# A change to a kernel

A Trainium2 kernel in raw Bass. Each change is traced through the code before it is run; then its result is given, and at the end why.

## The inputs

From the reference program:

~~~python
kernel_name = 'mk_adaln_attn_ffn_d2_seqx_r4_0cb072'
~~~

The reference program's inputs, by name, type and shape:

~~~text
x: float32 [8, 512, 256]
condB_tauraws: float32 [8]
cond_256: float32 [8, 64]
condB_bn2: float32 [8]
cond_1024: float32 [8, 256]
itok_B_0_7: int32 [8]
itok_B_0_6: int32 [8]
L0_cond_tau_ctx: float32 []
L0_cond_Wg: float32 [256, 512]
L0_cond_bg: float32 [256]
L0_cond_Wn1: float32 [64, 256]
L0_cond_bn1: float32 [64]
L0_cond_Wsoma: float32 [256, 256]
L0_cond_bsoma: float32 [256]
L0_cond_Wtemp: float32 [256, 256]
L0_cond_btemp: float32 [256]
L0_cond_Wout: float32 [256, 256]
L0_cond_gamma: float32 [256]
L0_cond_beta: float32 [256]
L0_attn_W_in: float32 [1024, 256]
L0_attn_conv_w: float32 [512, 1, 4]
L0_attn_conv_b: float32 [512]
L0_attn_W_x: float32 [96, 512]
L0_attn_W_dt: float32 [512, 64]
L0_attn_b_dt: float32 [512]
L0_attn_A_raw: float32 [16, 512]
L0_attn_D: float32 [512]
L0_attn_W_out: float32 [256, 512]
L0_cond2_weight: float32 [8, 256, 256]
L0_cond2_bias: float32 [8, 256]
L0_ffn_Wg: float32 [256, 8]
L0_ffn_bg: float32 [8]
L0_ffn_W1: float32 [8, 256, 512]
L0_ffn_b1: float32 [8, 512]
L0_ffn_W2: float32 [8, 512, 256]
L0_ffn_b2: float32 [8, 256]
L1_cond_wi: float32 [1024, 256]
L1_cond_wo: float32 [256, 1024]
L1_cond_common_wi_a: float32 [16, 256]
L1_cond_common_wi_b: float32 [1024, 16]
L1_cond_common_wo_a: float32 [16, 1024]
L1_cond_common_wo_b: float32 [256, 16]
L1_cond_experts_wi_a: float32 [8, 16, 256]
L1_cond_experts_wi_b: float32 [8, 1024, 16]
L1_cond_experts_wo_a: float32 [8, 16, 1024]
L1_cond_experts_wo_b: float32 [8, 256, 16]
L1_attn_Wq: float32 [512, 256]
L1_attn_Wk: float32 [512, 256]
L1_attn_Wv: float32 [2048, 256]
L1_cond2_down_w: float32 [8, 256, 128]
L1_cond2_down_b: float32 [8, 128]
L1_cond2_up_w: float32 [8, 128, 256]
L1_cond2_up_b: float32 [8, 256]
L1_cond2_ln_g: float32 [8, 256]
L1_cond2_ln_b: float32 [8, 256]
L1_ffn_Wg: float32 [256, 32]
L1_ffn_W1: float32 [32, 256, 128]
L1_ffn_W2: float32 [32, 128, 256]
L1_ffn_W3: float32 [32, 256, 128]
L1_ffn_Ws1: float32 [256, 256]
L1_ffn_Ws2: float32 [256, 256]
L1_ffn_Ws3: float32 [256, 256]
~~~

## The kernel

This version passes the check below. Parts that the changes do not touch are left out, as marked.

~~~python
from contextlib import ExitStack
import numpy as np
import concourse.bass as bass
from concourse import mybir
F32 = mybir.dt.float32
BF16 = mybir.dt.bfloat16
I32 = mybir.dt.int32
ALU = mybir.AluOpType
ACT = mybir.ActivationFunctionType
X = mybir.AxisListType.X
P = 128
B = 8
T = 512
TT = T // P
D = 256
# ... lines 16 to 28 left out
E1, K1, H1 = 32, 4, 128
ES = 2
N = B * T
CAP = 4 * (B * T * K1) // E1
EPS = 1e-5
EARLY = 16
# ... lines 35 to 40 stand in the diff
    def __init__(self, experts, chosen, most):
        self.E, self.K = experts, chosen
        self.cap = most
        self.region = most + P
        tiles = N * chosen // P + experts
        self.tiles = (tiles + 3) // 4 * 4
        self.spare = experts * self.region
        self.none = self.spare + self.tiles * P
        self.places = self.none + P * TT * K1
M0 = Mixture(E0, K0, N)
M1 = Mixture(E1, K1, CAP)
class Tensors:
    pass
class Chain:
    def __init__(self, eng, sem):
        self.eng, self.sem, self.n = eng, sem, 0
    def step(self, ins):
        ins.then_inc(self.sem, 1)
        self.n += 1
    def all_but(self, k):
        if self.n > k:
            self.eng.wait_ge(self.sem, self.n - k)
    def link(self, ins):
        self.step(ins)
        self.eng.wait_ge(self.sem, self.n)
def build(nc, a, out):
    with ExitStack() as ctx:
        uses = {}
        def sb(name, shape, dt=F32, scope=ctx):
            uses[name] = uses.get(name, 0) + 1
            return scope.enter_context(nc.sbuf_tensor(f"{name}_{uses[name]}", shape, dt))
        sems = []
        def sem(name, scope=ctx):
            s = scope.enter_context(nc.semaphore(name))
            sems.append(s)
            return s
        ps = ctx.enter_context(nc.psum_tensor("ps", [P, 8, 512], F32))
        ident = sb("ident", [P, P])
# ... lines 79 to 84 left out
        zeros = sb("zeros", [P, D])
        off = sb("off", [P, E0 + E1])
        steps = sb("steps", [P, N // P])
        tile_no = sb("tile_no", [P, -(-M1.tiles // P)])
        own = sb("own", [P, TT, K1])
        slot = sb("slot", [P, TT, K1])
        new_slot = sb("new_slot", [P, TT, K1], I32)
        new_pl = sb("new_pl", [P, TT, K1], I32)
        carry = sb("carry", [P, E1])
        x = sb("x", [P, DC, T])
# ... lines 95 to 101 stand in the diff
            return nc.dram_tensor(name, shape, dt).ap()
        for M, n in ((M0, "0"), (M1, "1")):
            M.sorted = dram("sorted" + n, [M.places, D])
            M.list = dram("list" + n, [M.places, 1], I32)
            M.slots = dram("slots" + n, [N * M.K + M.places, D])
            M.weight = dram("weight" + n, [B + 1, P, TT * M.K])
        x1d = dram("x1d", [B, P, DC, T])
        modd = dram("modd", [NTR, T])
        bcd = dram("bcd", [2, 2 * NS, T])
        resd = dram("resd", [B, P, TT, D])
        def number_slots(pool, M):
            return pool.iota(slot[:, :, :], pattern=[[P * M.K, TT], [1, K1]], base=0, channel_multiplier=M.K,
# ... lines 114 to 116 left out
        with ExitStack() as st:
            nowhere = [sb("nowhere", [P, M.places // P], I32, scope=st) for M in (M0, M1)]
            with nc.Block() as block:
                @block.gpsimd
                def _(pool):
                    pool.memset(zeros[:], 0.0).then_inc(masks, 1)
                    for M, t in ((M0, nowhere[0]), (M1, nowhere[1])):
                        F = M.places // P
                        pool.iota(t[:, :], pattern=[[1, F]], base=N * M.K, channel_multiplier=F).then_inc(masks, 1)
# ... lines 126 to 134 left out
                    pool.iota(off[:, 0:E0], pattern=[[M0.region, E0]], base=-1, channel_multiplier=0, **small).then_inc(masks, 1)
                    pool.iota(off[:, E0:], pattern=[[M1.region, E1]], base=-1, channel_multiplier=0, **small).then_inc(masks, 1)
                    pool.iota(steps[:, :], pattern=[[P, N // P]], base=0, channel_multiplier=0, **small).then_inc(masks, 1)
                    pool.iota(tile_no[:, :], pattern=[[P, -(-M1.tiles // P)]], base=0, channel_multiplier=1, **small).then_inc(masks, 1)
                    pool.iota(own[:, :, :], base=0, **pairs, **small).then_inc(masks, 1)
                    number_slots(pool, M0).then_inc(masks, 1)
                @block.sync
                def _(sp):
                    sp.wait_ge(masks, 3)
                    for M, t in ((M0, nowhere[0]), (M1, nowhere[1])):
                        sp.dma_start(M.list.rearrange("(p f) o -> p (f o)", p=P), t[:, :]).then_inc(scratch, 16)
                        sp.dma_start(M.sorted[M.spare:M.spare + P, :], zeros[:, :]).then_inc(scratch, 16)
                    for q in range(TT * K0):
                        sp.dma_start(M0.slots[N * K0 + P * q:N * K0 + P * (q + 1), :], zeros[:, :]).then_inc(scratch, 16)
                    sp.dma_start(M0.weight[B], zeros[:, 0:TT * K0]).then_inc(scratch, 16)
                    sp.wait_ge(scratch, (5 + TT * K0) * 16)
        def load_first(st):
            def sb(name, shape, dt=F32):
                return st.enter_context(nc.sbuf_tensor("w_" + name, shape, dt))
# ... lines 154 to 185 left out
            with nc.Block() as block:
                @block.sync
                def _(sp):
                    for t, name in loads:
                        sp.dma_start(t if isinstance(t, bass.AP) else t[:], a[name]).then_inc(ld, 16)
# ... lines 191 to 236 left out
        def load_second(st):
            def sb(name, shape, dt=F32):
                return st.enter_context(nc.sbuf_tensor("w_" + name, shape, dt))
# ... lines 240 to 242 left out
            Wg1 = sb("Wg1", [P, DC, E1])
# ... lines 244 to 246 left out
            Wsh = sb("Wsh", [P, ES, 2 * DC * H1 + D])
            ld = sem("second_weights_loaded")
            clear = sem("second_padding_cleared")
            with nc.Block() as block:
                @block.gpsimd
                def _(pool):
                    pool.memset(carry[:], 0.0).then_inc(clear, 1)
                    number_slots(pool, M1).then_inc(clear, 1)
                @block.sync
                def _(sp):
                    for t, name in ((wi, "wi"), (wo, "wo"), (Wg1, "Wg1"),
                                    (Wq, "Wq"), (Wk, "Wk"), (Wv, "Wv"), (Wsh, "Wsh")):
                        sp.dma_start(t if isinstance(t, bass.AP) else t[:], a[name]).then_inc(ld, 16)
            return wi, wo, Lr, Wg1, Wq, Wk, Wv, Wsh, ld
        for M, n in ((M0, "first"), (M1, "second")):
# ... lines 262 to 267 stand in the diff
        z_slots = sem("slots_cleared")
        first_sem = len(sems)
        r_lg, r_st, r_ex, r_sel, r_cum = (sem("route_" + n) for n in ("logits", "dve_step", "exp", "selected", "counted"))
# ... lines 271 to 279 stand in the diff
        c_in, c_ctx = sem("cond_x_loaded", stage), sem("cond_context_ready", stage)
        c_h1, c_md, c_soma, c_gate, c_tg, c_out, c_var = (
            sem("cond_" + n, stage) for n in ("hidden_product", "mod_product", "soma_product", "gate_product",
# ... lines 283 to 307 left out
        f_id, f_w, f_y, f_ya = (sem("subject_" + n, stage) for n in ("loaded", "weights", "product", "ready"))
        def product(pe, dst, pairs, done=None):
            for i, (lhsT, rhs) in enumerate(pairs):
                last = pe.matmul(dst, lhsT, rhs, start=(i == 0), stop=(i == len(pairs) - 1))
            if done is not None:
                last.then_inc(done, 1)
        def choose(dve, ch, gate_exp, logits, probs, tmp, srt, small, E, K, k=0):
# ... lines 315 to 325 left out
            kth = srt[:, :, K - 1:K].to_broadcast([P, TT, E])
            ch.link(dve.tensor_tensor(tmp[:, 0], probs, kth, ALU.is_gt))
            ch.link(dve.tensor_tensor(tmp[:, 1], probs, kth, ALU.is_equal))
            ch.link(dve.tensor_reduce(small[:, 2, :], tmp[:, 0], X, ALU.add))
            for t in range(TT):
# ... lines 331 to 337 stand in the diff
            for t in range(TT):
# ... lines 339 to 349 stand in the diff
                                      ALU.is_le))
            ch.link(dve.tensor_tensor(tmp[:, 1], tmp[:, 1], tmp[:, 2], ALU.mult))
            ch.link(dve.tensor_tensor(tmp[:, 0], tmp[:, 0], tmp[:, 1], ALU.add))
        def route_tensors(M, st):
            E, K = M.E, M.K
# ... lines 355 to 362 left out
            v.pl = sb("pl", [P, TT, K], scope=st)
            v.pw = sb("pw", [P, TT, K], scope=st)
            v.rows = sb("rows", [P, TT, D], scope=st)
            return v
        def route_logits(pe, M, bank, src, Wr):
            for t in range(TT):
                product(pe, ps[:, bank, t * M.E:(t + 1) * M.E], [(src[:, k, t * P:(t + 1) * P], Wr[:, k, :])
                                                                 for k in range(DC)], r_lg)
        def turn(pe, bank, src, done):
            for t in range(TT):
                for j in range(DC):
                    pe.transpose(ps[:, bank + t // 2, (t % 2) * D + j * P:(t % 2) * D + (j + 1) * P],
                                 src[:, j, t * P:(t + 1) * P], ident[:, :]).then_inc(done, 1)
        def halves(bank):
            return ps[:, bank, :].rearrange("p (t d) -> p t d", t=2)
        def count_choices(pe, M, v, bank, k=0):
            E = M.E
            pe.wait_ge(r_sel, k + 1)
            pe.matmul(ps[:, bank, 0:TT * E], tri_b[:, :], v.chosen[:, :, :].rearrange("p t e -> p (t e)"),
                      start=True, stop=False)
            for q in range(1, TT):
                pe.matmul(ps[:, bank, q * E:TT * E], ones_b[:, :],
                          v.chosen[:, 0:TT - q, :].rearrange("p t e -> p (t e)"), start=False, stop=(q == TT - 1))
            product(pe, ps[:, bank, TT * E:(TT + 1) * E],
                    [(ones_b[:, :], v.chosen[:, q, :]) for q in range(TT)], r_cum)
        def select(dve, ch, M, v, bank, bias=None, k=0):
            E, K = M.E, M.K
            dve.wait_ge(r_lg, TT * (k + 1))
            logits = ps[:, bank, 0:TT * E].rearrange("p (t e) -> p t e", t=TT)
            if bias is not None:
                ch.link(dve.tensor_tensor(v.lg[:, :, :], logits, bias.unsqueeze(1).to_broadcast([P, TT, E]), ALU.add))
                logits = v.lg[:, :, :]
            choose(dve, ch, r_ex, logits, v.pb[:, :, :], v.tmp, v.srt, v.small, E, K, k)
            finish_choice(dve, ch, v.tmp, v.small, E, K)
            ch.link(dve.tensor_copy(v.chosen[:, :, :], v.tmp[:, 0]))
            dve.tensor_tensor(v.wgt[:, :, :], v.tmp[:, 0], v.pb[:, :, :], ALU.mult).then_inc(r_sel, 1)
# ... lines 399 to 404 left out
        def place_pairs(dve, ch, M, v, bank, limit=False, k=0):
            E, K = M.E, M.K
            base = off[:, 0:E0] if M is M0 else off[:, E0:]
            pb, wgt, tmp, srt, small, pl, pw = v.pb, v.wgt, v.tmp, v.srt, v.small, v.pl, v.pw
            dve.wait_ge(r_cum, k + 1)
            counts = ps[:, bank, 0:TT * E].rearrange("p (t e) -> p t e", t=TT)
            ch.link(dve.tensor_tensor(tmp[:, 1], counts,
                                      carry[:, 0:E].unsqueeze(1).to_broadcast([P, TT, E]), ALU.add))
            ch.step(dve.tensor_tensor(carry[:, 0:E], carry[:, 0:E], ps[:, bank, TT * E:(TT + 1) * E], ALU.add))
            if limit:
                ch.link(dve.tensor_scalar(tmp[:, 2], tmp[:, 1], float(M.cap), None, ALU.is_le))
                ch.link(dve.tensor_tensor(tmp[:, 0], tmp[:, 0], tmp[:, 2], ALU.mult))
                ch.link(dve.tensor_tensor(wgt[:, :, :], wgt[:, :, :], tmp[:, 2], ALU.mult))
            ch.link(dve.tensor_tensor(tmp[:, 1], tmp[:, 1], base.unsqueeze(1).to_broadcast([P, TT, E]),
                                      ALU.add))
            ch.link(dve.tensor_scalar(tmp[:, 1], tmp[:, 1], -1.0, float(M.none), ALU.mult, ALU.add))
            ch.link(dve.tensor_tensor(tmp[:, 1], tmp[:, 1], tmp[:, 0], ALU.mult))
            for t in range(TT):
                ch.step(dve.max(srt[:, t, :], tmp[:, 1, t, :]))
            ch.all_but(0)
            ch.link(dve.tensor_scalar(pl[:, :, :], srt[:, :, 0:K], -1.0, float(M.none), ALU.mult, ALU.add))
            dve.tensor_copy(new_slot[:, :, :], slot[:, :, :]).then_inc(r_pl, 1)
            ch.link(dve.scalar_tensor_tensor(out=pw[:, :, :], in0=pl[:, :, :], scalar=float(M.none),
                                             in1=own[:, :, 0:K], op0=ALU.is_equal, op1=ALU.mult))
            dve.tensor_tensor(new_pl[:, :, 0:K], pl[:, :, :], pw[:, :, :], ALU.add).then_inc(r_pl, 1)
            dve.wait_ge(r_pl, (2 + K) * k + 1)
            ch.step(dve.tensor_scalar(slot[:, :, :], slot[:, :, :], float(T * K), None, ALU.add))
            for i in range(K):
                ch.link(dve.tensor_tensor(tmp[:, 2], tmp[:, 1], srt[:, :, i:i + 1].to_broadcast([P, TT, E]),
                                          ALU.is_equal))
                ch.link(dve.tensor_tensor(tmp[:, 2], tmp[:, 2], wgt[:, :, :], ALU.mult))
                dve.tensor_reduce(pw[:, :, i], tmp[:, 2], X, ALU.add).then_inc(r_pl, 1)
                dve.wait_ge(r_pl, (2 + K) * k + i + 3)
        def store_weights(sp, b, M, v, k=0):
            sp.wait_ge(r_pl, (2 + M.K) * (k + 1))
            sp.dma_start(M.weight[b], v.pw[:, :, :].rearrange("p t k -> p (t k)")).then_inc(r_out, 16)
# ... lines 441 to 450 left out
        def second_pe(pe, v, part):
            if part == 0:
                route_logits(pe, M1, 7, ya, Wg1)
                turn(pe, 4, ya, r_tr)
            elif part == 1:
                pe.wait_ge(r_ra, 1)
                pe.wait_ge(r_rd, 1)
                shared_up(pe, 0)
            elif part == 2:
                pe.wait_ge(r_ex, 1)
                shared_up(pe, 1)
            elif part == 3:
                pe.wait_ge(h_hh, 1)
                turn(pe, 4, xa, h_xt)
            elif part == 4:
                pe.wait_ge(h_hh, ES)
                count_choices(pe, M1, v, 7)
            else:
                pe.wait_ge(h_st, 2)
                for t in range(TT):
                    product(pe, ps[:, 4 + t // 2, (t % 2) * D:(t % 2 + 1) * D],
                            [(v.hh[:, e, t * P:(t + 1) * P], Wsh[:, e, 2 * DC * H1:]) for e in range(ES)], h_dn)
        def second_act(act, v, part):
            if part == 0:
                act.wait_ge(r_ex, 1)
                act.activation(v.pb[:, :, :], v.pb[:, :, :], ACT.Exp).then_inc(r_ex, 1)
                act.wait_ge(r_tr, TT * DC)
                act.activation(v.rows[:, 0:2, :], halves(4), ACT.Copy).then_inc(r_ra, 1)
                act.activation(v.rows[:, 2:4, :], halves(5), ACT.Copy).then_inc(r_rd, 1)
            elif part <= ES:
                e = part - 1
                act.wait_ge(h_up, 2 * e + 1)
                act.activation(v.si[:, e, :], ps[:, 4 + 2 * e, :], ACT.Silu).then_inc(h_si, 1)
            else:
                act.wait_ge(h_xt, TT * DC)
                for i in range(2):
                    act.activation(v.res[:, 2 * i:2 * i + 2, :], halves(4 + i), ACT.Copy).then_inc(h_st, 1)
# ... lines 488 to 498 stand in the diff
                                  ALU.add).then_inc(h_acc, 1)
        def second_store(sp, b, v):
            store_weights(sp, b, M1, v)
# ... lines 502 to 504 left out
        def route_second_last(b, loads):
            with ExitStack() as st:
                v = second_tensors(st)
                m = table_tensors(M1, st)
# ... lines 509 to 532 stand in the diff
                product(pe, ps[:, 4 + j, :], [(ws[:, k * D + j * P:k * D + (j + 1) * P], xm[:, k, :]) for k in range(DC)],
                        f_y)
        def subject_bias(act, ys, k=0):
# ... lines 536 to 539 left out
        def route_pe(pe, n, v, k=0):
            if n == 3:
                subject_product(pe)
            elif n == 4:
                pe.wait_ge(f_ya, DC * (k + 1))
                route_logits(pe, M0, 4, v.ys, Wg0)
# ... lines 546 to 548 left out
            elif n == 7:
                pe.wait_ge(r_ra, k + 1)
                count_choices(pe, M0, v, 4, k)
        def route_act(act, n, v, k=0):
# ... lines 553 to 557 left out
            elif n == 6:
                if k:
                    act.wait_ge(M0.listed, 32 * TT * M0.K * k)
                act.wait_ge(r_tr, TT * DC * (k + 1))
                act.activation(v.rows[:, 0:2, :], halves(4), ACT.Copy).then_inc(r_ra, 1)
                act.activation(v.rows[:, 2:4, :], halves(5), ACT.Copy).then_inc(r_rd, 1)
        def route_dve(dve, n, v, ch, k=0):
# ... lines 565 to 568 left out
            elif n == 8:
                if k:
                    dve.wait_ge(r_out, 32 * k)
                    dve.wait_ge(M0.listed, 32 * TT * M0.K * k)
# ... lines 573 to 638 left out
        def cond_act(act, n, c, k):
# ... lines 640 to 655 left out
            elif n == 6:
                act.wait_ge(c_sum, NTR * (k + 1))
                for j in range(DC):
                    act.activation(c.tempo[:, j, :], ps[:, 6 + j, :], ACT.Copy).then_inc(c_tempo, 1)
# ... lines 660 to 662 left out
            elif n == 7:
                for j in range(DC):
                    act.wait_ge(c_out, DC * k + j + 1)
                    act.activation(c.oc[:, j, :], ps[:, 6 + j, :], ACT.Copy).then_inc(c_oc, 1)
# ... lines 667 to 720 left out
        def ahead_pe(pe, n, m, k):
            if n == 8:
                pe.wait_ge(c_y, DC * (k + 1))
                if k >= 2:
                    pe.wait_ge(r_pl, (2 + M0.K) * (k - 2) + 1)
# ... lines 726 to 744 left out
        def ahead_act(act, n, m, c, k):
            if n == 8:
                for j in range(JI):
                    act.wait_ge(m_x, JI * k + j + 1)
                    act.activation(m.xs[:, j, :], ps[:, 4 + j, :], ACT.Copy).then_inc(m_tap, 1)
# ... lines 750 to 753 left out
            elif n == 11:
                act.wait_ge(m_dt, k + 1)
                act.activation(dts[:, :], ps[0:DTR, 4, :], ACT.Copy).then_inc(m_dts, 1)
                act.wait_ge(m_bc, k + 1)
                act.wait_ge(c_mst, 16 * (k + 1))
                act.activation(c.small[:, :], ps[0:2 * NS, 5, :], ACT.Copy).then_inc(m_bcr, 1)
# ... lines 760 to 775 left out
        def spread_row(sp, m, b, which, n):
            dst, done = (m.bb, s_bl) if which == 0 else (m.cb, s_cl)
            sp.dma_start(dst[:, n % 2, :], bcd[b % 2, NS * which + n].partition_broadcast(P)).then_inc(done[n % 2], 16)
# ... lines 779 to 797 left out
        def table_tensors(M, st):
# ... lines 799 to 803 left out
            m.G = -(-M.tiles // P)
            m.le = sb("le", [P, m.G, M.E], scope=st)
            m.ti = sb("ti", [P, 3, m.G], scope=st)
            return m
        def tile_table(dve, M, m):
            E, NT, J = M.E, M.tiles, M.cap // P
            base = off[:, 0:E0] if M is M0 else off[:, E0:]
            cmpn, nt, ends, pend, le, ti = m.cmpn, m.nt, m.ends, m.pend, m.le, m.ti
            ch = Chain(dve, t_st)
            ch.link(dve.scalar_tensor_tensor(out=pend[:, :], in0=carry[:, 0:E], scalar=float(M.cap), in1=base,
                                             op0=ALU.min, op1=ALU.add))
            ch.link(dve.tensor_scalar(pend[:, :], pend[:, :], 1.0, None, ALU.add))
            dve.tensor_copy(tab_p[:, 0:E], pend[0:1, :]).then_inc(t_tb, 1)
# ... lines 817 to 820 left out
            tile = tile_no[:, 0:m.G]
            shape = [P, m.G, E]
            ch.link(dve.tensor_tensor(le[:, :, :], ends[:, :].unsqueeze(1).to_broadcast(shape),
                                      tile.unsqueeze(2).to_broadcast(shape), ALU.is_le))
            ch.link(dve.tensor_reduce(ti[:, 0, :], le[:, :, :], X, ALU.add))
            ch.link(dve.tensor_tensor(le[:, :, :], le[:, :, :], nt[:, :].unsqueeze(1).to_broadcast(shape), ALU.mult))
# ... lines 827 to 852 stand in the diff
                v = route_tensors(M, st)
                v.ys = sb("ys", [P, DC, T], scope=st)
                m = table_tensors(M, st)
                with nc.Block() as block:
                    @block.sync
# ... lines 858 to 870 stand in the diff
                            route_pe(pe, n, v)
                        turn_table(pe, m)
                    @block.scalar
# ... lines 874 to 879 stand in the diff
                        for n in range(9):
                            route_dve(dve, n, v, rt)
                        rt.all_but(0)
                        tile_table(dve, M, m)
        def mixers(m):
            v, c = m.v, m.c
            last = NS * B
            def behind(b):
                return b - 1 if 1 <= b < B else None
            def next_up(b):
                return b + 1 if b + 1 < B else None
            with nc.Block() as block:
                @block.sync
                def _(sp):
                    def load_subject(k):
# ... lines 895 to 901 left out
                        subject = sp.value_load(ids[0:1, 0:1], min_val=0, max_val=7)
# ... lines 903 to 917 left out
                    for b in range(B):
                        k, kc = behind(b), next_up(b)
                        for n in range(NS):
                            N = NS * b + n
# ... lines 922 to 929 left out
                            if n == 10 and b + 2 < B:
# ... lines 931 to 941 left out
                            if n == 9 and k is not None:
                                store_weights(sp, k, M0, v, k)
                            sp.dma_start(M1.slots[P * N:P * (N + 1), :], zeros[:, :]).then_inc(z_slots, 16)
                            if n == 13 and kc is not None:
                                store_rows_bc(sp, c, kc)
                    load_subject(B - 1)
                    sp.wait_ge(f_w, 16 * B)
                    sp.wait_ge(z_slots, 16 * last)
                @block.gpsimd
# ... lines 951 to 957 stand in the diff
                        pe.wait_ge(s_pd, N + 1)
                        for j in range(JI):
                            ins = pe.matmul(ps[:, j, :], ident[:, :], m.hs[:, N % 3, j, :], start=False,
# ... lines 961 to 965 left out
                    def gate_products(k):
                        pe.wait_ge(m_pre, JI * (k + 1))
                        for j in range(JI):
                            product(pe, ps[:, 4 + j, :], [(Win[:, i, DI + j * P:DI + (j + 1) * P], y[:, i, :])
                                                          for i in range(DC)], m_z)
                    def out_product():
                        for j in range(DC):
                            product(pe, ps[:, 4 + j, :], [(Wo[:, i, j * P:(j + 1) * P], v.go[:, i, :])
# ... lines 974 to 978 left out
                    for b in range(B):
# ... lines 980 to 1001 left out
                    pe.wait_ge(s_y, JI * B)
# ... lines 1003 to 1036 left out
                def _(dve):
# ... lines 1038 to 1074 left out
                    for b in range(B):
                        k, kc = behind(b), next_up(b)
                        for n in range(NS):
                            N = NS * b + n
# ... lines 1079 to 1096 left out
                    gate(B - 1)
                    add_out(B - 1)
        def experts(M, wu, wd, biases=None):
            E, NT = M.E, M.tiles
# ... lines 1101 to 1107 stand in the diff
                hd = sb("hd", [P, 2, JK * P], scope=st)
                hT = sb("hT", [P, 2, JK * P], scope=st)
                og = sb("og", [P, 4, D], scope=st)
                def pipeline(eng, last, look, *stages):
                    lead = 8
                    back = max([lag for lag, stage in stages if look and lag <= 4], default=0)
                    for k0 in range(0, lead, 4):
                        entry = look(k0, -min(k0, back), 4) if look else {}
                        for k in range(k0, k0 + 4):
                            for lag, stage in stages:
                                if k >= lag:
                                    stage(k - lag, (k - lag) // 4, (k - lag) % 4, entry.get(k - k0 - lag))
                    with eng.Fori(lead // 4, NT // 4) as i:
                        entry = look(i * 4, -back, 4) if look else {}
                        for g in range(4):
                            for lag, stage in stages:
                                stage(i * 4 + (g - lag), i + (g - lag) // 4, (g - lag) % 4, entry.get(g - lag))
                    entry = look(NT, -back, 0) if look and back else {}
                    for k in range(NT, NT + last):
                        for lag, stage in stages:
                            if k - lag < NT:
                                stage(k - lag, (k - lag) // 4, (k - lag) % 4, entry.get(k - NT - lag))
                def reuse(eng, s, value):
                    if not isinstance(value, int) or value > 0:
                        eng.wait_ge(s, value)
                def reader(eng, table, most):
                    regs = [eng.alloc_register(f"entry_{i}_{E}") for i in range(8)]
                    def look(k, low, high):
                        eng.reg_load(regs[4 + low:4 + high], table[0:1, bass.ds(k + low, high - low)])
                        return {o: eng.snap(regs[4 + o], min_val=0, max_val=most)
                                for o in range(low, high)}
                    return look
                gated = biases is None
                up_read = e_hid if gated else e_pre
# ... lines 1142 to 1165 stand in the diff
                    def _(pe):
# ... lines 1167 to 1172 stand in the diff
                        def up(t, r, s, e):
                            pe.wait_ge(e_cx, t + 1)
                            reuse(pe, up_read, t - 1)
                            product(pe, ps[:, 2 + s % 2, 0:width], [(xT[:, s % 2, k * P:(k + 1) * P], wu[:, e, k, :])
                                                                    for k in range(DC)], e_up)
                        def turn_hidden(t, r, s, _):
                            pe.wait_ge(e_hid, t + 1)
                            reuse(pe, e_ch, t - 1)
                            for j in range(JK):
                                ins = pe.transpose(ps[:, 4 + s % 2, j * P:(j + 1) * P], hd[:, s % 2, j * P:(j + 1) * P],
                                                   ident[:, :])
                            ins.then_inc(e_th, 1)
                        def down(t, r, s, e):
                            pe.wait_ge(e_ch, t + 1)
                            reuse(pe, e_od, t - 1)
                            product(pe, ps[:, 6 + s % 2, 0:D], [(hT[:, s % 2, j * P:(j + 1) * P], wd[:, e, j, :])
                                                                for j in range(JK)], e_dn)
                        pipeline(pe, 4, reader(pe, tab_e, E - 1), (0, turn_rows), (1, up), (3, turn_hidden), (4, down))
                    @block.scalar
                    def _(act):
# ... lines 1193 to 1198 stand in the diff
                            reuse(act, e_hid, t - 1)
                            act.activation(pre[:, s % 2, 0:H1], ps[:, 2 + s % 2, 0:H1], ACT.Silu).then_inc(e_act, 1)
                        def gelu(t, r, s, _):
                            act.wait_ge(e_pre, t + 1)
                            reuse(act, e_th, t - 1)
                            act.activation(hd[:, s % 2, :], pre[:, s % 2, :], ACT.Gelu).then_inc(e_hid, 1)
                        def copy_hidden(t, r, s, _):
                            act.wait_ge(e_th, t + 1)
                            reuse(act, e_dn, t - 1)
                            act.activation(hT[:, s % 2, :], ps[:, 4 + s % 2, 0:JK * P], ACT.Copy).then_inc(e_ch, 1)
                        pipeline(act, 3, None, (0, copy_rows), (1, silu if gated else gelu), (3, copy_hidden))
                    @block.vector
                    def _(dve):
                        def gate(t, r, s, _):
                            dve.wait_ge(e_act, t + 1)
                            reuse(dve, e_th, t - 1)
                            dve.tensor_tensor(hd[:, s % 2, :], pre[:, s % 2, 0:H1], ps[:, 2 + s % 2, H1:2 * H1],
                                              ALU.mult).then_inc(e_hid, 1)
                        def add_bias(t, r, s, e):
                            dve.wait_ge(e_up, t + 1)
                            reuse(dve, e_hid, t - 1)
                            dve.tensor_tensor(pre[:, s % 2, :], ps[:, 2 + s % 2, 0:width], biases[0][:, e, :],
                                              ALU.add).then_inc(e_pre, 1)
                        def finish(t, r, s, e):
                            dve.wait_ge(e_dn, t + 1)
# ... lines 1224 to 1228 left out
                            ins.then_inc(e_od, 1)
                        pipeline(dve, 4, None if gated else reader(dve, tab_e, E - 1), (1, gate if gated else add_bias), (4, finish))
        def fetch_first(sp, b):
            for t in range(TT):
                sp.dma_start(rg[:, t, :], M0.slots.rearrange("(b t p k) d -> b t p (k d)", t=TT, p=P, k=K0)[b, t]
                             ).then_inc(M0.fetched[t], 16)
            sp.dma_start(pw[:, :], M0.weight[b]).then_inc(M0.fetched[TT], 16)
        def combine_second():
            M, H = M1, TT // 2
            with ExitStack() as st:
# ... lines 1239 to 1241 left out
                with nc.Block() as block:
                    @block.sync
                    def _(sp):
# ... lines 1245 to 1261 left out
                        sp.dma_start(pw[:, :, :], M.weight[0:B].rearrange("b p c -> p b c")).then_inc(q_ld, 16)
# ... lines 1263 to 1268 left out
                        for s in range(GR):
                            for h in range(2):
                                sp.wait_ge(q_out[s][h], 16 * (B // GR))
# ... lines 1272 to 1372 left out
        def combine_and_feed(b, before):
            M = M0
            with ExitStack() as st:
# ... lines 1376 to 1383 left out
                with nc.Block() as block:
# ... lines 1385 to 1388 left out
                    def _(pe):
# ... lines 1390 to 1394 left out
                        for t in range(TT):
                            pe.wait_ge(q_acc, t + 1)
                            for j in range(DC):
                                pe.transpose(ps[:, j, t * P:(t + 1) * P], acc[:, t, j * P:(j + 1) * P],
                                             ident[:, :]).then_inc(q_tr, 1)
# ... lines 1400 to 1429 left out
                    def _(act):
# ... lines 1431 to 1438 left out
                        for j in range(DC):
                            act.activation(y[:, j, :], ps[:, 6 + j, :], ACT.Copy).then_inc(l_oc, 1)
# ... lines 1441 to 1472 left out
        def attention(b, before):
            NPJ = NH + 4 * TT
            with ExitStack() as st:
# ... lines 1476 to 1487 left out
                def bank_of(i):
                    return i % 4 if i < EARLY else 4 + i % 4 if i < EARLY + 4 else 6 + i % 2
                with nc.Block() as block:
# ... lines 1491 to 1497 stand in the diff
                        sp.wait_ge(d_id, 16)
                        profile = sp.value_load(ids[0:1, 1:2], min_val=0, max_val=7)
                        sp.dma_start(wa[:, :], a["Wad"][profile]).then_inc(d_w, 16)
# ... lines 1501 to 1587 left out
                    def _(act):
                        def evacuate(i):
# ... lines 1590 to 1597 left out
                            act.activation(dst, ps[:, bank_of(i), :], ACT.Copy).then_inc(a_ea, 1)
# ... lines 1599 to 1616 left out
                        for u in range(NH):
# ... lines 1618 to 1623 left out
                            for m in (0, 2):
# ... lines 1625 to 1631 left out
                                act.activation(pT[:, i % 2, :, m, 2 * q * P:2 * (q + 1) * P],
                                               ps[:, 4, :].rearrange("p (h n) -> p h n", h=2), ACT.Copy).then_inc(p_ta, 1)
# ... lines 1634 to 1671 left out
        def clear_semaphores():
            nums = sorted(s.num for s in sems[first_sem:])
# ... lines 1674 to 1704 left out
        h_up, h_si, h_hh, h_dn, h_acc, h_xt, h_st = (sem("shared_" + n, stage) for n in ("up", "silu", "hidden", "down", "accumulated",
# ... lines 1706 to 1815 left out
~~~

## The check

Each version is built for the chip and then run in the instruction-level simulator with its race detector on. The run must end, and the outputs must be finite and agree with the reference within bounds. A version can fail by a data race, a semaphore race, a deadlock, NaN or inf, wrong values, a read of memory that it has not written, or a refusal by the build. The simulator fills memory that was never written with NaN and refuses most reads of bytes that still belong to an earlier tile.

## Change 1, to the kernel above

~~~diff
--- before.py
+++ after.py
@@ -35,6 +35,7 @@
 LORA = P + 512 + 2 * P + D
 GR = 4
 TABLE_STEPS = 15
+EARLY_TILE = 7
 GATE_EPS = 1e-9
 TEMP = 5.0
 class Mixture:
@@ -95,7 +96,7 @@
         y = sb("y", [P, DC, T])
         ids = sb("ids", [1, 2], I32)
         tab_e = sb("tab_e", [1, M1.tiles], I32)
-        tab_r = sb("tab_r", [1, M1.tiles], I32)
+        tile_list = sb("tile_list", [P, -(-M1.tiles // P)], I32)
         tab_z = sb("tab_z", [1, M1.tiles], I32)
         tab_p = sb("tab_p", [1, E1], I32)
         def dram(name, shape, dt=F32):
@@ -262,6 +263,7 @@
             M.loaded = sem(f"expert_weights_loaded_{n}")
             M.listed = sem(f"pairs_listed_{n}")
             M.padded = sem(f"regions_padded_{n}")
+            M.indexed = sem(f"tile_lists_read_{n}")
             M.stored = [sem(f"tile_stored_{n}_{i}") for i in range(4)]
             M.gathered = [sem(f"rows_gathered_{n}_{i}") for i in range(4)]
             M.fetched = [sem(f"outputs_fetched_{n}_{t}") for t in range(TT + 1)]
@@ -271,9 +273,8 @@
         r_tr, r_ra, r_rd, r_out = (sem("route_" + n) for n in ("rows_turned", "rows_copied_act", "rows_copied_dve", "stored"))
         r_pl = sem("route_places_ready")
         t_st, t_tr, t_tb = (sem("tiles_" + n) for n in ("table_step", "table_turned", "table_ready"))
-        e_id = [sem(f"tile_slots_{i}") for i in range(4)]
-        e_tx, e_cx, e_up, e_pre, e_act, e_hid, e_th, e_ch, e_dn, e_od = (
-            sem("tile_" + n) for n in ("rows_turned", "rows_copied", "up", "biased", "activated", "hidden",
+        e_lf, e_id, e_tx, e_cx, e_up, e_pre, e_act, e_hid, e_th, e_ch, e_dn, e_od = (
+            sem("tile_" + n) for n in ("lists_read", "lists_ready", "rows_turned", "rows_copied", "up", "biased", "activated", "hidden",
                                        "hidden_turned", "hidden_copied", "down", "out_ready"))
         stage_sem = len(sems)
         stage = ctx.enter_context(ExitStack())
@@ -331,7 +332,7 @@
                 ch.step(dve.tensor_tensor_scan(tmp[:, 2, t, :], tmp[:, 1, t, :], tmp[:, 1, t, :], 0.0,
                                                ALU.add, ALU.max))
             ch.all_but(0)
-        def send_pairs(pool, M, v, k, done):
+        def send_rows(pool, M, v, k):
             pool.wait_ge(r_ra, k + 1)
             pool.wait_ge(r_rd, k + 1)
             pool.wait_ge(r_pl, (2 + M.K) * k + 2)
@@ -339,11 +340,11 @@
                 for i in range(M.K):
                     pool.indirect_dma_start(M.sorted, bass.IndirectOffsetOnAxis(new_pl[:, t, i:i + 1], 0),
                                             v.rows[:, t, :], None).then_inc(M.listed, 16)
+        def send_slots(pool, M):
             for t in range(TT):
                 for i in range(M.K):
                     pool.indirect_dma_start(M.list, bass.IndirectOffsetOnAxis(new_pl[:, t, i:i + 1], 0),
                                             new_slot[:, t, i:i + 1], None).then_inc(M.listed, 16)
-            pool.wait_ge(M.listed, done)
         def finish_choice(dve, ch, tmp, small, E, K):
             ch.link(dve.tensor_scalar(small[:, 2, :], small[:, 2, :], -1.0, float(K), ALU.mult, ALU.add))
             ch.link(dve.tensor_tensor(tmp[:, 2], tmp[:, 2], small[:, 2, :].unsqueeze(2).to_broadcast([P, TT, E]),
@@ -488,11 +489,15 @@
         def second_dve(dve, v):
             ch = Chain(dve, r_st)
             select(dve, ch, M1, v, 7)
+            second_hidden(dve, v)
+            place_pairs(dve, ch, M1, v, 7, limit=True)
+            second_sum(dve, v)
+        def second_hidden(dve, v):
             for e in range(ES):
                 dve.wait_ge(h_si, e + 1)
                 dve.wait_ge(h_up, 2 * e + 2)
                 dve.tensor_tensor(v.hh[:, e, :], v.si[:, e, :], ps[:, 5 + 2 * e, :], ALU.mult).then_inc(h_hh, 1)
-            place_pairs(dve, ch, M1, v, 7, limit=True)
+        def second_sum(dve, v):
             for i in range(2):
                 dve.wait_ge(h_dn, 2 * i + 2)
                 dve.tensor_tensor(v.res[:, 2 * i:2 * i + 2, :], v.res[:, 2 * i:2 * i + 2, :], halves(4 + i),
@@ -509,24 +514,38 @@
                 with nc.Block() as block:
                     @block.gpsimd
                     def _(pool):
-                        send_pairs(pool, M1, v, 0, 32 * TT * K1 * (b + 1))
+                        send_rows(pool, M1, v, 0)
+                        pool.wait_ge(M1.listed, 16 * TT * K1 * (2 * b + 1))
                     @block.tensor
                     def _(pe):
-                        for part in range(6):
-                            second_pe(pe, v, part)
+                        second_pe(pe, v, 0)
+                        count_choices(pe, M1, v, 2)
+                        second_pe(pe, v, 1)
                         turn_table(pe, m)
+                        second_pe(pe, v, 2)
+                        second_pe(pe, v, 3)
+                        pe.wait_ge(h_hh, ES)
+                        second_pe(pe, v, 5)
                     @block.scalar
                     def _(act):
-                        for part in range(4):
-                            second_act(act, v, part)
+                        second_act(act, v, 0)
+                        second_act(act, v, 1)
+                        pad_regions(act, M1, E1 // 2, E1 // 2)
+                        second_act(act, v, 2)
+                        second_act(act, v, 3)
                     @block.vector
                     def _(dve):
-                        second_dve(dve, v)
+                        ch = Chain(dve, r_st)
+                        select(dve, ch, M1, v, 7)
+                        place_pairs(dve, ch, M1, v, 2, limit=True)
                         tile_table(dve, M1, m)
+                        second_hidden(dve, v)
+                        second_sum(dve, v)
                     @block.sync
                     def _(sp):
+                        pad_regions(sp, M1, 0, E1 // 2)
                         second_store(sp, b, v)
-                        pad_regions(sp, M1)
+                        sp.wait_ge(M1.padded, 16 * E1)
                         sp.wait_ge(M1.loaded, 16 * len(loads))
         def subject_product(pe):
             for j in range(DC):
@@ -827,26 +846,29 @@
             ch.link(dve.tensor_reduce(ti[:, 1, :], le[:, :, :], X, ALU.add))
             ch.link(dve.tensor_tensor(ti[:, 1, :], tile, ti[:, 1, :], ALU.subtract))
             ch.link(dve.tensor_scalar(ti[:, 2, :], ti[:, 0, :], float(E), None, ALU.is_equal))
-            ch.link(dve.tensor_scalar(ti[:, 1, :], ti[:, 1, :], float(P), None, ALU.mult))
-            ch.link(dve.scalar_tensor_tensor(out=ti[:, 1, :], in0=ti[:, 0, :], scalar=float(M.region),
+            ch.link(dve.scalar_tensor_tensor(out=ti[:, 1, :], in0=ti[:, 0, :], scalar=float(M.region // P),
                                              in1=ti[:, 1, :], op0=ALU.mult, op1=ALU.add))
             ch.link(dve.tensor_tensor(ti[:, 0, :], ti[:, 0, :], ti[:, 2, :], ALU.subtract))
-            ch.link(dve.tensor_scalar(ti[:, 2, :], ti[:, 1, :], float(M.spare), None, ALU.min))
-            dve.wait_ge(t_tr, 3 * m.G)
+            ch.link(dve.tensor_scalar(ti[:, 2, :], ti[:, 1, :], float(M.spare // P), None, ALU.min))
+            ch.link(dve.tensor_scalar(ti[:, 2, :], ti[:, 2, :], float(P), None, ALU.mult))
+            dve.tensor_copy(tile_list[:, 0:m.G], ti[:, 1, :]).then_inc(t_tb, 1)
+            dve.wait_ge(t_tr, 2 * m.G)
             dve.tensor_copy(tab_e[:, 0:NT], ps[0:1, 0, 0:NT]).then_inc(t_tb, 1)
-            dve.tensor_copy(tab_r[:, 0:NT], ps[0:1, 1, 0:NT]).then_inc(t_tb, 1)
-            dve.tensor_copy(tab_z[:, 0:NT], ps[0:1, 2, 0:NT]).then_inc(t_tb, 1)
+            dve.tensor_copy(tab_z[:, 0:NT], ps[0:1, 1, 0:NT]).then_inc(t_tb, 1)
         def turn_table(pe, m):
             pe.wait_ge(t_st, TABLE_STEPS)
-            for c in range(3):
+            for c in range(2):
                 for g in range(m.G):
-                    product(pe, ps[0:1, c, g * P:(g + 1) * P], [(m.ti[:, c, g:g + 1], ident[:, :])], t_tr)
-        def pad_regions(sp, M):
-            sp.wait_ge(t_tb, 1)
-            with sp.Fori(0, M.E) as e:
-                row = sp.value_load(tab_p[0:1, bass.ds(e, 1)], min_val=0, max_val=M.spare - P)
-                sp.dma_start(M.sorted[bass.ds(row, P), :], zeros[:, :]).then_inc(M.padded, 16)
-            sp.wait_ge(M.padded, 16 * M.E)
+                    product(pe, ps[0:1, c, g * P:(g + 1) * P], [(m.ti[:, 2 * c, g:g + 1], ident[:, :])], t_tr)
+        def pad_regions(eng, M, first, count):
+            regs = [eng.alloc_register(f"pad_{M.E}_{first}_{i}") for i in range(8)]
+            eng.wait_ge(t_tb, 1)
+            for e0 in range(first, first + count, 8):
+                n = min(8, first + count - e0)
+                eng.reg_load(regs[0:n], tab_p[0:1, e0:e0 + n])
+                for i in range(n):
+                    row = eng.snap(regs[i], min_val=0, max_val=M.spare - P)
+                    eng.dma_start(M.sorted[bass.ds(row, P), :], zeros[:, :]).then_inc(M.padded, 16)
         def route_last(b, loads):
             M = M0
             with ExitStack() as st:
@@ -858,13 +880,13 @@
                     def _(sp):
                         sp.dma_start(x1d[b], xm[:, :, :]).then_inc(r_out, 16)
                         load_experts(sp, M, loads)
-                        store_weights(sp, b, M, v)
-                        pad_regions(sp, M)
                         sp.wait_ge(r_out, 32)
+                        sp.wait_ge(M.padded, 16 * M.E)
                         sp.wait_ge(M.loaded, 16 * len(loads))
                     @block.gpsimd
                     def _(pool):
-                        send_pairs(pool, M, v, 0, 32 * TT * M.K * (b + 1))
+                        send_rows(pool, M, v, 0)
+                        pool.wait_ge(M.listed, 16 * TT * M.K * (2 * b + 1))
                     @block.tensor
                     def _(pe):
                         for n in range(9):
@@ -874,6 +896,8 @@
                     def _(act):
                         for n in range(9):
                             route_act(act, n, v)
+                        pad_regions(act, M, 0, M.E)
+                        store_weights(act, b, M, v)
                     @block.vector
                     def _(dve):
                         rt = Chain(dve, r_st)
@@ -951,7 +975,9 @@
                 def _(pool):
                     pool.memset(m.dA[:, :, :, 0:1], 0.0).then_inc(s_cut, 1)
                     for k in range(B - 1):
-                        send_pairs(pool, M0, v, k, 32 * TT * M0.K * (k + 1))
+                        send_rows(pool, M0, v, k)
+                        send_slots(pool, M0)
+                        pool.wait_ge(M0.listed, 32 * TT * M0.K * (k + 1))
                 @block.tensor
                 def _(pe):
                     def add_state(N):
@@ -1101,7 +1127,12 @@
             width = wu.shape[3]
             JK = wd.shape[2]
             with ExitStack() as st:
-                idt = sb("idt", [P, 4], I32, scope=st)
+                G = -(-NT // P)
+                in_group = [min(P, NT - P * g) for g in range(G)]
+                idt = sb("idt", [P, NT], I32, scope=st)
+                li = sb("li", [P, G, P], I32, scope=st)
+                lf = sb("lf", [P, G, P], scope=st)
+                lists = ps[:, EARLY_TILE % 2, 256:256 + NT]
                 xg = sb("xg", [P, 4, D], scope=st)
                 xT = sb("xT", [P, 2, D], scope=st)
                 pre = sb("pre", [P, 2, width], scope=st)
@@ -1142,24 +1173,30 @@
                 with nc.Block() as block:
                     @block.sync
                     def _(sp):
-                        def load_rows(t, r, s, _):
+                        def load_rows(t, r, s, row):
                             reuse(sp, e_tx, t - 3)
-                            row = sp.value_load(tab_z[0:1, bass.ds(t, 1)], min_val=0, max_val=M.spare)
                             sp.dma_start(xg[:, s, :], M.sorted[bass.ds(row, P), :]).then_inc(M.gathered[s], 16)
-                        def load_slots(t, r, s, _):
-                            reuse(sp, M.stored[s], r * 16)
-                            row = sp.value_load(tab_r[0:1, bass.ds(t, 1)], min_val=0, max_val=M.none - P)
-                            sp.dma_start(idt[:, s:s + 1], M.list[bass.ds(row, P), :]).then_inc(e_id[s], 16)
-                        pipeline(sp, 4, None, (0, load_rows), (4, load_slots))
+                        pipeline(sp, 0, reader(sp, tab_z, M.spare), (0, load_rows))
                         for s in range(4):
                             sp.wait_ge(M.stored[s], 16 * (NT // 4))
                     @block.gpsimd
                     def _(pool):
                         def scatter(t, r, s, _):
-                            pool.wait_ge(e_id[s], r * 16 + 16)
                             pool.wait_ge(e_od, t + 1)
-                            pool.indirect_dma_start(M.slots, bass.IndirectOffsetOnAxis(idt[:, s:s + 1], 0),
+                            pool.indirect_dma_start(M.slots, bass.IndirectOffsetOnAxis(idt[:, t:t + 1], 0),
                                                     og[:, s, :], None).then_inc(M.stored[s], 16)
+                        send_slots(pool, M)
+                        pool.wait_ge(M.listed, 32 * TT * M.K * B)
+                        for g in range(G):
+                            pool.indirect_dma_start(li[0:in_group[g], g, :], None,
+                                                    M.list.rearrange("(c q) o -> c (q o)", q=P),
+                                                    bass.IndirectOffsetOnAxis(tile_list[0:in_group[g], g:g + 1], 0)
+                                                    ).then_inc(M.indexed, 16)
+                        pool.wait_ge(M.indexed, 16 * G)
+                        for g in range(G):
+                            n = in_group[g]
+                            pool.tensor_copy(lf[0:n, g, :], li[0:n, g, :]).then_inc(e_lf, 1)
+                        pool.wait_ge(e_id, 1)
                         for t in range(NT):
                             scatter(t, t // 4, t % 4, None)
                     @block.tensor
@@ -1167,6 +1204,11 @@
                         def turn_rows(t, r, s, _):
                             pe.wait_ge(M.gathered[s], r * 16 + 16)
                             reuse(pe, e_cx, t - 1)
+                            if isinstance(t, int) and t == EARLY_TILE:
+                                for g in range(G):
+                                    n = in_group[g]
+                                    pe.wait_ge(e_lf, g + 1)
+                                    pe.transpose(lists[:, P * g:P * g + n], lf[0:n, g, :], ident[0:n, 0:n])
                             for j in range(DC):
                                 ins = pe.transpose(ps[:, s % 2, j * P:(j + 1) * P], xg[:, s, j * P:(j + 1) * P], ident[:, :])
                             ins.then_inc(e_tx, 1)
@@ -1193,6 +1235,8 @@
                         def copy_rows(t, r, s, _):
                             act.wait_ge(e_tx, t + 1)
                             reuse(act, e_up, t - 1)
+                            if isinstance(t, int) and t == EARLY_TILE:
+                                act.activation(idt[:, :], lists, ACT.Copy).then_inc(e_id, 1)
                             act.activation(xT[:, s % 2, :], ps[:, s % 2, 0:D], ACT.Copy).then_inc(e_cx, 1)
                         def silu(t, r, s, _):
                             act.wait_ge(e_up, t + 1)
@@ -1491,7 +1535,9 @@
                     @block.gpsimd
                     def _(pool):
                         if before is not None:
-                            send_pairs(pool, M1, v, 0, b * (32 * TT * K1))
+                            send_rows(pool, M1, v, 0)
+                            send_slots(pool, M1)
+                            pool.wait_ge(M1.listed, b * (32 * TT * K1))
                     @block.sync
                     def _(sp):
                         sp.dma_start(ids[0:1, 1:2], a["profile"][b]).then_inc(d_id, 16)
~~~

### Trace

1. The diff, in order.
- Constant `EARLY_TILE = 7`. `tab_r` becomes `tile_list` [P, G] int32.
- New `M.indexed`. Four `e_id` become one `e_id`, plus `e_lf`.
- `send_pairs` splits into `send_rows` and `send_slots`; the final wait moves to the callers.
- `second_dve` splits into `second_hidden` and `second_sum`.
- `route_second_last`: counts go to bank 2, the table moves earlier, padding is split over SP and ACT, slots are deferred.
- `tile_table`: `ti[:,1]` in units of P, `tile_list` copied, two turned rows instead of three.
- `pad_regions`: unrolled with 8 registers, on the engine it is given, SP or ACT.
- `route_last`: pad and weight store on ACT, slots deferred.
- `mixers` and `attention`: `send_rows`, `send_slots`, wait.
- `experts`: `idt` [P, NT], `li`, `lf`, `lists` in bank 1; gather, cast, transpose and copy of the lists; `load_rows` through `reader`.

2. Names and counts. The semaphore tuple has 12 targets and 12 strings. Is `TABLE_STEPS = 15` still right? Removed from the chain is the multiply of `ti[:,1]` by P; added is the multiply of `ti[:,2]` by P. The number of links is unchanged. `t_tb` receives tab_p, tile_list, tab_e, tab_z: four, as before, with tab_p first on in-order DVE, so `eng.wait_ge(t_tb, 1)` still means tab_p. `t_tr` gets 2*G increments and the wait is `2 * m.G`.

3. Table values. M1.cap = 4*4096*4/32 = 2048, region = 2176 = 17*128, spare = 69632 = 544*128, tiles = 128+32 = 160. For expert e, local tile j, `ti[:,1]` = 17e + j; for a spare tile it is 544 + j, j at most 159, so 703. The list has places = 69632+20480+2048 = 92160, or 720 rows of 128. In bounds. `ti[:,2]` is min(.,544)*128, hence at most M.spare, matching the reader's `most`. `2 * c` picks rows 0 and 2. Row 1 leaves through `tile_list`, after its last link.

4. `route_second_last` PE order: could the new order deadlock?
- PE part 0 gives logits (bank 7) and turned rows (4, 5). `count_choices` waits `r_sel` 1, from DVE `select`, which needs `r_lg` and ACT's exp in ACT part 0.
- PE part 1 waits `r_ra`, `r_rd`, from ACT part 0. `turn_table` waits 15 steps of DVE, which reaches `tile_table` after `place_pairs` on `r_cum`.
- ACT part 1 precedes its pad wait on `t_tb`; that comes from DVE with no further ACT help. DVE `second_hidden` e=0 needs `h_si` 1 and `h_up` 2, both from before.
- PE part 2 needs `r_ex`; ACT part 2 follows the pads; DVE e=1 follows. Part 3 waits `h_hh` 1, part 5 waits `h_hh` 2 and `h_st` 2. Every wait has an earlier producer.

5. Banks there. Counts use bank 2, columns 0 to 159; the table now uses banks 0 and 1 only, so dropping its third row freed bank 2. The second group's start clears only the `has_written` bits of the finished first group; the Trainium skill's PSUM page says data stays. `shared_up(pe, 1)` overwrites bank 7 after `r_ex`, as in the old order and later in time. Part 3 rewrites banks 4 and 5 after `h_hh` 1, when ACT has read 4 and DVE has read 5.

6. DVE hazards after removing `second_hidden` from between `select` and `place_pairs`. `select` leaves `wgt` unlinked, announced only by `r_sel`. `place_pairs` begins with `dve.wait_ge(r_cum, k + 1)`, and PE produced `r_cum` after waiting on `r_sel`. That orders `wgt` and the later write of `tmp[:, 0]`. The carry update is a `step`; the next `link` waits for the full count, so `tile_table` reads it settled.

7. Pads. Are the pads racing with `send_rows`? Pad rows start at min(carry, cap)+base+1, the first free row, and run 128 rows, inside region = cap+P. Pairs land before that or at none+own. They are disjoint. SP takes experts 0 to 15, ACT 16 to 31, and SP waits `16 * E1`, the whole total. Registers are reloaded only after the sequencer has issued the prior group's DMAs, and each group takes fresh snaps. In `route_last`, ACT's weight store and SP's x1d share `r_out`; the only wait shown in that block is the total, 32.

8. `listed` arithmetic, b = 7, K1 = 4, TT = 4. Seven earlier samples give 7*512 = 3584; `send_rows` adds 256 for 3840; the wait is 16*16*15 = 3840. In `experts`, `send_slots` adds 256, and 32*16*8 = 4096 matches. `new_pl` and `new_slot` are outer tensors; the printed writers are in `place_pairs`, and none runs between. Each wait is for everything issued so far.

9. Gather. `li[0:n, g, :]` gets row `tile_list[p, g]` of 128 entries; tile number p+128g from `tile_no`. Groups are 128 and 32 for M1. The wait is 16*G after both. The cast is SBUF to SBUF on GpSimd, legal. The transpose of [n,128] with `ident[0:n, 0:n]` fills [128, n] at columns 256+128g; the end is 416, under 512. All NT columns and 128 partitions are written before ACT copies. Values stay near 16384+92160, below 2^24. Unused list places hold the `nowhere` initial values, so no unwritten read.

10. Bank 1 at tile 7: s = 3, bank 1; xg's transposes use columns 0 to 255. PE waits `e_cx` 6, so ACT has read tile 5 from bank 1. The `e_tx` increment is on the last transpose, and the TensorE page states matmuls complete in order. ACT waits `e_tx` 8, copies `idt`, then xT. PE returns to bank 1 at tile 9 after `e_cx` 8. ACT's queue is strict FIFO, so is the `idt` read over then? `e_cx` 8 is raised by the instruction behind it on the same datapath, which closes it.

11. Does delaying every scatter stall the pipeline? Scatter 0 needs `e_id`. The prologue runs k = 0..7 with integer t, so the branch fires exactly once per stage. At k = 7, PE's `turn_rows(7)` comes before `down(3)`; ACT's `copy_rows(7)` needs `e_up` 6, issued at k = 6. DVE by k = 7 runs `finish(3)`, using og slots 0 to 3 for the first time. `finish(4)`, which would need a store, comes at k = 8. ACT's earlier `copy_hidden(3)` needs `turn_hidden(3)` at k = 6. SP's load of tile 7 needs `e_tx` 4. So tile 7 is safe, and it is reached. No cycle.

12. `pipeline(sp, 0, reader(...), (0, load_rows))`: back = 0, each entry loads 4 values for offsets 0..3, the Fori covers tiles 8 to 159, the tail is empty. All 160 tiles are loaded, so `gathered` is complete.

13. Space: `li` and `lf` 1024 bytes each at G = 2, `idt` 640 against 16, less about 630 from `tab_r`: about 2 KiB more in a scoped block; the total cannot be formed. Register use rises by 8s, with no printed limit.

14. Forecast. The riskiest new access is `idt` read by the scatters through bank 1; `pool.wait_ge(e_id, 1)` with the tile-7 placement closes it. No fault remains in the printed lines; left are space and register limits.

Verdict before the run: it passes the check (chance of passing: 85 in 100).

### Result

The version passed the check. It also gave the right result on a Trainium2 chip.

## Why change 1 passed

A near version failed with a data race:

~~~text
RaceCondition: Single-core race (core 0)
READ(hh_2) without proper synchronization with prior op WRITE(hh_2) which is DVE instruction #2575, but this READ is only synchronized with DVE instructions through #2574.
Prior Instruction I-11992 : DVE TensorTensor wait:S[shared_up]>=4 out=[dt.float32@hh_2_set+512:[[1024, 128], [1, 512]]] in=[dt.float32@si_2_set+512:[[1024, 128], [1, 512]], dt.float32@ps_set+3584:[[4096, 128], [1, 512]]] op=AluOpType.mult  update:S[shared_hidden]++1
[cut]
~~~

From that version to this one:

~~~diff
--- before.py
+++ after.py
@@ -525,4 +525,5 @@
                         second_pe(pe, v, 2)
                         second_pe(pe, v, 3)
+                        pe.wait_ge(h_hh, ES)
                         second_pe(pe, v, 5)
                     @block.scalar
~~~

The place most easily broken is the down product of `second_pe` part 5, which reads `v.hh[:, e, ...]` for both experts, while its own wait is only `pe.wait_ge(h_st, 2)`. That semaphore comes from ACT copies that depend on PE part 3, and part 3 waits only `h_hh` 1. ACT has finished its second Silu by then, but nothing there says that DVE has multiplied `hh[:, 1]`.

Before the change, part 4 held `pe.wait_ge(h_hh, ES)` ahead of `count_choices`, and so protected part 5 on the in-order PE stream. The change takes part 4 out and calls `count_choices` early. The separate line `pe.wait_ge(h_hh, ES)` before `second_pe(pe, v, 5)` restores the wait, with ES = 2.

The near version lacks just that line. Its message names the write at `hh_2_set+512`, gated by `shared_up` >= 4: that is e = 1 in `second_hidden`. The read is synchronized only through DVE #2574, one short of #2575. The reader is likely part 5's down product, and #2574 likely the e = 0 multiply; the message names neither.

The deciding rule is from the message, and the Trainium skill's overview says the same: engines run in parallel and are ordered only through semaphores. The passing version also gave the right result on the chip.

The trace in hindsight. Step 4 decided it in part: "part 5 waits `h_hh` 2 and `h_st` 2" cites the line that matters, but only to rule out deadlock. No step asks whether `hh[:, 1]` is written before the down product reads it, and step 14 puts the main risk in `idt` instead. Step 11's remark that `finish(4)` would need a store rests on left-out lines. The result settles the doubts of step 13 about space and registers: the version built and ran. It also agrees with step 11's finding that the pipeline does not stall.

To carry over. When a block of instructions is split or reordered and a part that carried a wait is dropped, list every later reader on that engine that relied on the wait, and check that each one still has it.
